# A change to a kernel

A Trainium2 kernel in raw Bass. Each change is traced through the code before it is run; then its result is given, and at the end why.

## The inputs

From the reference program:

~~~python
kernel_name = 'mk_macaron_d1_jaxref_r8_58b2b0'
~~~

The reference program's inputs, by name, type and shape:

~~~text
L0_attn_x: float32 [32, 256, 128]
L0_attn_Wq: float32 [128, 128]
L0_attn_bq: float32 [128]
L0_attn_Wk: float32 [128, 128]
L0_attn_bk: float32 [128]
L0_attn_Wv: float32 [128, 128]
L0_attn_bv: float32 [128]
L0_attn_gamma: float32 [128]
L0_attn_beta: float32 [128]
L0_ffn_k0: bool [256, 512]
L0_ffn_k1: bool [512, 512]
L0_ffn_k2: bool [512, 128]
L0_ffn_s0: float32 []
L0_ffn_s1: float32 []
L0_ffn_s2: float32 []
~~~

## The kernel

This version passes the check below. Parts that the changes do not touch are left out, as marked.

~~~python
import numpy as np
from contextlib import ExitStack
import concourse.bass as bass
from concourse import mybir
from concourse.alu_op_type import AluOpType as ALU
F32 = mybir.dt.float32
F16 = mybir.dt.float16
U8 = mybir.dt.uint8
ACT = mybir.ActivationFunctionType
AX = mybir.AxisListType
RMAX = bass.bass_isa.ReduceOp.max
P = 128
SEQ = 256
TILE = 512
TT = TILE // P
HEADS, HD = 16, 8
GROUPS, LANES = 4, 4
ROWS = 32
PARTS = 3
SLOTS = PARTS + 1
CTX_ROWS = ROWS // 2
V_COLS = ROWS + CTX_ROWS
UNITS = 32
PAIRS = UNITS // 2
HALF = 16
HB = 8
MAXES = HB // 2
HIDDEN = 512
KC = HIDDEN // P
EPS = 1e-5
XN_SCALE = 2.0 ** 8
W0_UNIT = 0.5
W1_UNIT = 2.0 ** -8
Q_MAX = 2.0 ** 13
M_UNIT = 2.0 ** -14
FFN_OUT = 0.5 * 2 * 2 / (XN_SCALE * W0_UNIT / 2 * W1_UNIT)
PACE_ZERO = {5 + piece * 25 // 14: piece for piece in range(15)}
PACE_FIRST = {int(30 * ((piece - 1) / 13) ** 0.8): piece for piece in range(1, 15)}
PACE_SECOND = {4 + piece * 26 // 14: piece for piece in range(15)}
PACE_LAST = {3 + piece: piece for piece in range(15)}
MISC = [("CT0", 4), ("LNT", 9), ("Q", 12), ("K", 15), ("CT1", 18), ("V", 31)]
AT = dict(MISC)
AT_ZERO = {"LNT": 2, "Q": 4, "K": 6, "V": 8}
AT_CONTEXT_LAST = (0, 3, 5, 7, 8)
AT_LAST = {"CT0": 3, "CT1": 9}
AT_MAX = (10, 17, 25, 2)
PREP_USES = ("LNT", "Q", "K", "V")
Z_USES = 10
Q_SPREADS = PARTS + 1
SPREADS = Q_SPREADS + PARTS
SPREADS_FIRST = 4
WARM_UP = 16
AT_STATS_PREP, AT_STATS_B, AT_STATS_A = 6, 7, 26
AT_STATS_TAIL = (12, 21)
AT_STATS_TAIL_LAST, AT_STATS_A_LAST, AT_STATS_A_PACED = (8, 11), 15, 29
FFN_IN = {2: 0, 3: 1, 4: 2, 5: 3}
FFN_MID = ((6, 0, 2), (7, 2, 4), (8, 4, 8), (9, 8, 11), (10, 11, 14), (11, 14, 16))
FFN_MID_DONE = {7: 0, 8: 1, 10: 2, 11: 3}
FFN_RESIDUAL = 14
class Iteration:
    def __init__(self, t, par, cur=True, prev=True, prep=True, ffn_a=None, ffn_b=None,
                 next_a=None, misc_base=None, load=True, pace=None):
        self.t, self.par, self.cur, self.prev, self.prep = t, par, cur, prev, prep
        self.ffn_a, self.ffn_b = ffn_a, ffn_b
        self.pace = pace
        self.load = load
        self.next_a = next_a
        names = [n for n, _ in MISC if
                 (n in PREP_USES and prep) or (n in ("CT0", "CT1") and prev)]
        self.misc = {n: misc_base + i for i, n in enumerate(names)}
def macaron_layer(nc, x, wq, bq, wk, bk, wv, bv, gamma, beta, k0, k1, k2, s0, s1, s2, out):
    tokens = x.shape[0] * x.shape[1]
    TILES = tokens // TILE
    x_flat = x.rearrange("n s d -> (n s d)")
    out_flat = out.rearrange("n s d -> (n s d)")
    with ExitStack() as ctx:
        def sb(name, shape, dt=F32):
            return ctx.enter_context(nc.sbuf_tensor(name, shape, dt))
        def bank(name):
            return ctx.enter_context(nc.psum_tensor(name, [P, TILE], F32))
        def sem(name):
            return ctx.enter_context(nc.semaphore(name))
        ident = sb("ident", [P, P])
        ident16 = sb("ident16", [P, P], F16)
        lane_order = sb("lane_order", [P, P])
        k0_raw = sb("k0_raw", [P, 2, HIDDEN], U8)
        k1_raw = sb("k1_raw", [P, KC, HIDDEN], U8)
        k2_raw = sb("k2_raw", [P, KC, P], U8)
        w0 = sb("w0", [P, HIDDEN], F16)
        w0_diff = sb("w0_diff", [P, HIDDEN], F16)
        w1 = sb("w1", [P, KC, HIDDEN], F16)
        w2 = sb("w2", [P, KC, P], F16)
# ... lines 93 to 111 left out
        v_unscale = sb("v_unscale", [P, 1])
        wt_hi = sb("wt_hi", [P, 3, P], F16)
        wt_lo = sb("wt_lo", [P, 3, P], F16)
        gamma_b = sb("gamma_b", [P, P])
        beta_b = sb("beta_b", [P, P])
        bv_b = sb("bv_b", [P, P])
        minus_half = sb("minus_half", [P, TT])
        plus_half = sb("plus_half", [P, 3])
        eps = sb("eps", [P, TT])
        x0 = sb("x0", [P, TT, P])
        x1 = [sb(f"x1_{i}", [P, TT, P]) for i in range(2)]
        x2 = [sb(f"x2_{i}", [P, TT, P]) for i in range(2)]
        x3 = sb("x3", [P, TT, P])
        ffn_bn = sb("ffn_bn", [P, TT, 6])
        ffn_mv = sb("ffn_mv", [P, TT, 2])
        ffn_xc = sb("ffn_xc", [P, TT, P])
        ffn_ve = sb("ffn_ve", [P, TT])
        ffn_rs = sb("ffn_rs", [P, TT])
        ffn_xn = sb("ffn_xn", [P, TT, P])
        ffn_hi = sb("ffn_hi", [P, 9, TILE], F16)
        ffn_lo = sb("ffn_lo", [P, 9, TILE], F16)
        att_bn = sb("att_bn", [P, TT, 6])
        att_mv = sb("att_mv", [P, TT, 2])
        att_xc = sb("att_xc", [P, TT, P])
        att_ve = sb("att_ve", [P, TT])
        att_rs = sb("att_rs", [P, TT])
        att_xn = [sb(f"att_xn{i}", [P, TT, P]) for i in range(2)]
        att_hi = sb("att_hi", [P, TILE], F16)
        att_lo = sb("att_lo", [P, TILE], F16)
        qk_hi = [sb(f"{n}_hi", [P, TILE], F16) for n in "qk"]
        qk_lo = [sb(f"{n}_lo", [P, TILE], F16) for n in "qk"]
        q_rows = [sb(f"q_rows{i}", [P, GROUPS, TILE], F16) for i in range(2)]
        k_rows = [sb(f"k_rows{i}", [P, GROUPS, TILE], F16) for i in range(2)]
        v_cols = [sb(f"v_cols{i}", [P, TT, HEADS, V_COLS]) for i in range(2)]
        row_max = [sb(f"row_max{i}", [P, 2 * LANES, 2]) for i in range(2)]
        max_unit = sb("max_unit", [P, 2 * LANES, 2])
        max_scaled = sb("max_scaled", [P, 2 * LANES, 2])
        max_parts = sb("max_parts", [P, 2 * LANES, 2, 2], F16)
        max_rows = sb("max_rows", [4 * LANES, SEQ], F16)
        no_max = sb("no_max", [P, TILE], F16)
        probs = [sb(f"probs{i}", [P, LANES, TILE]) for i in range(2)]
        ctx_t = sb("ctx_t", [P, GROUPS, SEQ])
        den = sb("den", [P, 2, HEADS])
# ... lines 155 to 164 left out
        x1_beta = [sb(f"x1_beta{i}", [P, TT, P]) for i in range(2)]
        ps_z = [bank(f"ps_z{i}") for i in range(2)]
        ps_s = ctx.enter_context(nc.psum_tensor("ps_s", [P, 2, TILE], F32))
        ps_t = ctx.enter_context(nc.psum_tensor("ps_t", [P, 2, TILE], F32))
# ... lines 169 to 173 left out
        s_tile1 = sem("tile1_loaded")
        s_x0 = sem("x0_loaded")
        s_out = sem("out_stored")
        s_const = sem("consts_made")
        s_vfill = [sem(f"v_cols{i}_filled") for i in range(2)]
        s_kfill = [sem(f"k_rows{i}_filled") for i in range(2)]
        s_setd = sem("setup_vector")
        s_setp = sem("setup_pool")
        s_wt = sem("wt_transposed")
        s_wthi = sem("wt_hi_made")
        s_w1 = sem("w1_made")
        f_bn, f_mv, f_rs, f_xn = sem("ffn_bn_done"), sem("ffn_mv_done"), sem("ffn_rstd_steps"), sem("ffn_xn_done")
        z_full, z_hi, z_free = sem("z_full"), sem("z_hi_made"), sem("z_free")
        a_bn, a_mv, a_rs, a_xn = sem("att_bn_done"), sem("att_mv_done"), sem("att_rstd_steps"), sem("att_xn_done")
        m_full, m_hi, m_free = sem("misc_full"), sem("misc_hi_made"), sem("misc_free")
        mt_full, mt_free = sem("max_transposed"), sem("max_copied")
        s_spread = sem("rows_spread")
        s_full, s_max = sem("scores_full"), sem("max_done")
        s_mscaled = sem("max_scaled")
        s_mparts = sem("max_parts_made")
        s_mrows = sem("max_rows_placed")
        t_full, s_exp = sem("shifted_scores_full"), sem("exp_done")
        c_full, c_free = sem("context_full"), sem("context_copied")
        s_den = sem("den_inverted")
        s_y = sem("att_y_done")
        t_bn, t_mv, t_rs = sem("tail_bn_done"), sem("tail_mv_done"), sem("tail_rstd_steps")
# ... lines 200 to 202 left out
        def full(t, r):
            return Iteration(t, r, ffn_a=2 * t, ffn_b=2 * t + 1, next_a=2 * t + 2, misc_base=6 * t + 2)
        head = [Iteration(0, 0, prev=False, ffn_b=2, misc_base=4, load=False, pace=PACE_ZERO),
                Iteration(1, 1, ffn_b=3, next_a=4, misc_base=8)]
        LOOP_FROM, LOOP_TO = 2, TILES - 2
        T = TILES
        tail = [Iteration(T - 2, 0, ffn_a=2 * (T - 2), next_a=2 * (T - 2) + 1, misc_base=6 * (T - 2) + 2, pace=PACE_FIRST),
                Iteration(T - 1, 1, prep=False, ffn_a=2 * (T - 2) + 1, next_a=2 * (T - 2) + 2,
                          misc_base=6 * (T - 1) + 2, pace=PACE_SECOND),
                Iteration(T, 0, cur=False, prep=False, ffn_a=2 * (T - 2) + 2,
                          next_a=2 * (T - 2) + 3, misc_base=6 * (T - 1) + 4, pace=PACE_LAST)]
        LAST_FFN = 2 * T - 1
        assert (LOOP_TO - LOOP_FROM) % 2 == 0 and LOOP_FROM % 2 == 0
        def run(eng, steps):
            for it in head:
                steps(it)
            for t in range(LOOP_FROM, LOOP_TO):
                steps(full(t, t % 2))
            for it in tail:
                steps(it)
        CONST_IDENT, CONST_NORM = 4, 10
        SETD_W0, SETD_FFN, SETD_SQUARES, SETD_BOUND, SETD_FIT, SETD_ALL = 7, 11, 13, 15, 19, 24
        AT_WT, AT_WT_HI, AT_WT_LO = 11, 12, 13
        FIRST = {3: "LNT", 4: "Q", 5: "K", 6: "V"}
        def first_ffn(tile):
            return tile if isinstance(tile, int) and tile <= 3 else 2 * tile - 3
        def at(it, name):
            return (AT_LAST if not it.cur else AT if it.prev else AT_ZERO)[name]
# ... lines 231 to 244 left out
        def ffn_rests(it, s):
            if s:
                return ffn_work(it, s - 1)
            return [] if it.ffn_a is None or it.pace and 0 in it.pace.values() else [(it.ffn_a, True, 0)]
        def softmax_pairs(it, s):
            if not it.cur:
                return it.t - 1, 1 - it.par, (HALF // 2 + s,) if s < HALF // 2 else ()
            if s % 2:
                return it.t, it.par, ()
            if s < HALF:
                return it.t - 1, 1 - it.par, ((s + HALF) // 2,) if it.prev else ()
            return it.t, it.par, ((s - HALF) // 2,)
        def contexts(it, s):
            if not it.cur:
                return it.t - 1, 1 - it.par, (AT_CONTEXT_LAST.index(s) + 3,) if s in AT_CONTEXT_LAST else ()
            if s <= HALF + 1:
                return it.t - 1, 1 - it.par, (s // LANES + 3,) if it.prev and s % LANES == 1 else ()
            return it.t, it.par, ((s - HALF - 5) // LANES,) if s in (21, 25, 29) else ()
        def pair_of(p):
            return p // (PAIRS // 2), p // 2 % GROUPS, 2 * (p % 2)
        def softmax_lane(p):
            return 2 - 2 * (p % 2)
        def at_least(eng, s, n):
            if not isinstance(n, int) or n > 0:
                eng.wait_ge(s, n)
        block = ctx.enter_context(nc.Block())
        @block.sync
        def _(sp):
            def start_of(t):
                return t * (TILE * P) if isinstance(t, int) else sp.snap(t * (TILE * P))
            def tile_rows(flat, start):
                return flat[bass.ds(start, TILE * P)].rearrange("(b p a d) -> p b a d", b=2, p=P, a=2)
            def load_x(start):
                sp.dma_start(x0[:].rearrange("p (b a) d -> p b a d", b=2), tile_rows(x_flat, start)).then_inc(s_x0, 16)
            def store_x3(start):
                sp.dma_start(tile_rows(out_flat, start), x3[:].rearrange("p (b a) d -> p b a d", b=2)).then_inc(s_out, 16)
            def spread(par, lo, hi):
                for n in range(lo, hi):
                    if n < Q_SPREADS:
                        src = (qk_hi[0], qk_hi[0], qk_lo[0], no_max)[n]
                        sp.dma_start(q_rows[par][n::SLOTS, :, :], src[:]).then_inc(s_spread, 16)
                    else:
                        part = n - Q_SPREADS
                        sp.dma_start(k_rows[par][part::SLOTS, :, :],
                                     (qk_lo if part == 1 else qk_hi)[1][:]).then_inc(s_spread, 16)
            def place_max(t, par, hb):
                sp.wait_ge(mt_free, 4 * t + hb + 1)
                b, g0 = hb // 2, 2 * (hb % 2)
                sp.dma_start(q_rows[par][PARTS::ROWS // 2, g0:g0 + 2, b * SEQ:(b + 1) * SEQ],
                             max_rows[:]).then_inc(s_mrows, 16)
            load_x(start_of(0))
            for i, scale in enumerate((s0, s1, s2)):
                sp.dma_start(s_raw[:, i:i + 1], scale.partition_broadcast(P)).then_inc(s_ffn_in, 16)
            for dst, src in ((k0_raw, k0), (k1_raw, k1), (k2_raw, k2)):
                sp.dma_start(dst[:], src.rearrange("(c p) n -> p c n", p=P)).then_inc(s_ffn_in, 16)
            for i, w in enumerate((wq, wk, wv)):
                sp.dma_start(w_raw[:, i, :], w).then_inc(s_proj_in, 16)
            for i, b in enumerate((bq, bk, bv)):
                sp.dma_start(b_raw[:, i:i + 1], b.rearrange("(n a) -> n a", a=1)).then_inc(s_proj_in, 16)
            sp.dma_start(x3[:].rearrange("p (b a) d -> p b a d", b=2), tile_rows(x_flat, start_of(1))).then_inc(s_tile1, 16)
            for dst, src in ((gamma_b, gamma), (beta_b, beta), (bv_b, bv)):
                sp.dma_start(dst[:], src.partition_broadcast(P)).then_inc(s_norm_in, 16)
            sp.wait_ge(z_free, Z_USES)
            load_x(start_of(2))
            sp.wait_ge(m_free, 2)
            sp.wait_ge(s_const, CONST_NORM)
            spread(0, 0, Q_SPREADS)
            sp.wait_ge(s_kfill[1], 1)
            def steps(it):
                t, par = it.t, it.par
                if it.ffn_b is not None and it.load:
                    start = start_of(t + 2)
                    sp.wait_ge(z_free, Z_USES * (first_ffn(t + 1) + 1))
                    load_x(start)
                if it.prev:
                    place_max(t - 1, 1 - par, 3)
                if it.cur and it.prev:
                    place_max(t, par, 0)
                if it.ffn_a is not None and not it.pace:
                    start = start_of(t - 2)
                    sp.wait_ge(z_free, Z_USES * it.ffn_a + Z_USES)
                    store_x3(start)
                if it.prep:
                    sp.wait_ge(m_free, it.misc["K"] + 1)
                    if it.prev:
                        sp.wait_ge(t_full, PAIRS * t + 1)
                    spread(1 - par, 0, SPREADS_FIRST if it.prev else SPREADS)
                if it.cur and not it.prev:
                    place_max(t, par, 0)
                if it.cur:
                    place_max(t, par, 1)
                if it.prep and it.prev:
                    spread(1 - par, SPREADS_FIRST, SPREADS)
                if it.cur:
                    place_max(t, par, 2)
                if it.ffn_a is not None and it.pace:
                    start = start_of(t - 2)
                    sp.wait_ge(z_free, Z_USES * it.ffn_a + Z_USES)
                    store_x3(start)
            run(sp, steps)
            sp.wait_ge(z_free, Z_USES * (LAST_FFN + 1))
            store_x3(start_of(TILES - 1))
            sp.wait_ge(s_out, 16 * TILES)
        @block.gpsimd
        def _(pool):
            g = nc.gpsimd
            g.memset(ident[:], 0.0).then_inc(s_const, 1)
            g.memset(ident16[:], 0.0).then_inc(s_const, 1)
            pool.wait_ge(s_const, 2)
            for m in (ident, ident16):
                g.affine_select(out=m[:], in_=m[:], compare_op=ALU.not_equal, fill=1.0, base=0,
                                pattern=[[-1, P]], channel_multiplier=1).then_inc(s_const, 1)
            g.memset(minus_half[:], -0.5).then_inc(s_const, 1)
            g.memset(plus_half[:], 0.5).then_inc(s_const, 1)
            g.memset(eps[:], EPS).then_inc(s_const, 1)
            g.memset(max_unit[:], M_UNIT).then_inc(s_const, 1)
            g.memset(no_max[:], 0.0).then_inc(s_const, 1)
            pool.wait_ge(s_const, CONST_IDENT)
            for j in range(LANES):
                last = g.tensor_copy(lane_order[:].rearrange("p (j i x e) -> p j i x e", j=LANES, x=2, e=2)[:, j],
                                     ident[:].rearrange("p (x j e i) -> p j i x e", x=2, j=LANES, e=2)[:, j])
            last.then_inc(s_const, 1)
            g.memset(k_rows[0][:], -1.0 / M_UNIT).then_inc(s_kfill[0], 1)
            def normalize(dst, src, mv, xc, ve, rs, n, steps_done, k, done):
                shape = [P, n, P]
                g.tensor_tensor(ve[:], mv[:, :, 1], eps[:, 0:n], ALU.add).then_inc(steps_done, 1)
                g.tensor_tensor(xc[:], src, mv[:, :, 0:1].broadcast_to(shape), ALU.subtract)
                pool.wait_ge(steps_done, k + 1)
                g.tensor_tensor(rs[:], ve[:], minus_half[:, 0:n], ALU.pow).then_inc(steps_done, 1)
                pool.wait_ge(steps_done, k + 2)
                g.tensor_tensor(dst, xc[:], rs[:].unsqueeze(2).broadcast_to(shape), ALU.mult).then_inc(done, 1)
            def ffn_norm(f, src):
                at_least(pool, z_full, Z_USES * f - (Z_USES - 1))
                pool.wait_ge(f_mv, f + 1)
                normalize(ffn_xn[:], src[:], ffn_mv, ffn_xc, ffn_ve, ffn_rs, TT, f_rs, 2 * f, f_xn)
            def att_norm(t, par):
                pool.wait_ge(a_mv, t + 1)
                normalize(att_xn[par][:], x1[par][:], att_mv, att_xc, att_ve, att_rs, TT, a_rs, 2 * t, a_xn)
            def split_max(t, hb):
                n = 4 * t + hb
                pool.wait_ge(s_max, MAXES * (n + 1))
                at_least(pool, mt_full, n)
                g.tensor_tensor(max_scaled[:], row_max[hb % 2][:], max_unit[:], ALU.mult)
                g.tensor_tensor(max_parts[:, :, 0, :], row_max[hb % 2][:], max_unit[:], ALU.mult).then_inc(s_mscaled, 1)
                pool.wait_ge(s_mscaled, n + 1)
                g.tensor_tensor(max_parts[:, :, 1, :], max_scaled[:], max_parts[:, :, 0, :],
                                ALU.subtract).then_inc(s_mparts, 1)
            def tail_y(t, b, par, use):
                pool.wait_ge(s_base, t + 1)
                pool.wait_ge(m_free, use + 1)
                g.tensor_tensor(att_y[:], ctx_n[:], xn_bv[par][:, 2 * b:2 * b + 2, :], ALU.add).then_inc(s_y, 1)
            def tail_norm(t, b, par):
                n = 2 * t + b
                pool.wait_ge(t_mv, n + 1)
                normalize(tail_n[:], att_y[:], tail_mv, tail_xc, tail_ve, tail_rs, 2, t_rs, 2 * n, t_n)
                pool.wait_ge(t_n, 2 * n + 1)
                g.tensor_tensor(tail_g[:], tail_n[:], gamma_b[:].unsqueeze(1).broadcast_to([P, 2, P]),
                                ALU.mult).then_inc(t_n, 1)
                pool.wait_ge(t_n, 2 * n + 2)
                g.tensor_tensor(x2[par][:, 2 * b:2 * b + 2, :], tail_g[:], x1_beta[par][:, 2 * b:2 * b + 2, :],
                                ALU.add).then_inc(s_x2, 1)
            def tail_base(t, par):
                at_least(pool, s_x2, 2 * (t - 1))
                g.tensor_tensor(x1_beta[par][:], x1[par][:], beta_b[:].unsqueeze(1).broadcast_to([P, TT, P]), ALU.add)
                g.tensor_tensor(xn_bv[par][:], att_xn[par][:], bv_b[:].unsqueeze(1).broadcast_to([P, TT, P]),
                                ALU.add).then_inc(s_base, 1)
            pool.wait_ge(s_const, CONST_NORM)
            ffn_norm(0, x0)
            pool.wait_ge(s_setd, SETD_SQUARES)
            g.tensor_tensor(w_norm[:], w_bound[:], plus_half[:], ALU.pow).then_inc(s_setp, 1)
            pool.wait_ge(s_setd, SETD_BOUND)
            g.partition_all_reduce(w_most[:], w_inv[:], P, RMAX).then_inc(s_setp, 1)
            ffn_norm(1, x3)
            att_norm(0, 0)
            g.memset(k_rows[1][:], -1.0 / M_UNIT).then_inc(s_kfill[1], 1)
            g.memset(v_cols[1][:], 0.0).then_inc(s_vfill[1], 1)
            pool.wait_ge(s_vfill[1], 1)
            g.memset(v_cols[1][:, :, :, HD:HD + 1], 1.0).then_inc(s_vfill[1], 1)
            pool.wait_ge(s_norm_in, 16 * 3)
            def steps(it):
                t, par = it.t, it.par
# ... lines 426 to 442 left out
                    tail_y(t - 1, 1, 1 - par, it.misc["CT1"])
                    tail_norm(t - 1, 1, 1 - par)
                if it.cur:
                    split_max(t, 2)
                if it.next_a is not None:
                    ffn_norm(it.next_a, x2[1 - par])
            run(pool, steps)
        @block.tensor
        def _(pe):
            def bank_of(use):
                return ps_z[use % 2]
            def ffn_transpose(f):
                at_least(pe, z_free, Z_USES * f - 1)
                pe.wait_ge(f_xn, f + 1)
                for i in range(TT):
                    last = pe.transpose(bank_of(0)[:, i * P:(i + 1) * P], ffn_xn[:, i, :], ident[:])
                last.then_inc(z_full, 1)
            def ffn_in(f, m):
                pe.wait_ge(z_free, Z_USES * f + 1 + max(0, m - 1))
                o = bank_of(1 + m)
                pe.matmul(o[:], w0[:, m * P:(m + 1) * P], ffn_hi[:, 0, :], start=True, stop=False)
                pe.matmul(o[:], w0[:, m * P:(m + 1) * P], ffn_lo[:, 0, :], start=False, stop=True).then_inc(z_full, 1)
            def ffn_mid(f, n):
                m, k = n // KC, n % KC
                o = bank_of(5 + m)
                pe.wait_ge(z_free, Z_USES * f + max(2 + k, 4 + m))
                w = w1[:, k, m * P:(m + 1) * P]
                pe.matmul(o[:], w, ffn_hi[:, 1 + k, :], start=(k == 0), stop=False)
                last = pe.matmul(o[:], w, ffn_lo[:, 1 + k, :], start=False, stop=(k == KC - 1))
                if k == KC - 1:
                    last.then_inc(z_full, 1)
            def ffn_out(f, i, k):
                o = bank_of(9)[:, i * P:(i + 1) * P]
                if i == 0:
                    pe.wait_ge(z_free, Z_USES * f + max(6 + k, 8))
                pe.matmul(o, ffn_hi[:, 5 + k, i * P:(i + 1) * P], w2[:, k, :], start=(i == 0 and k == 0),
                          stop=False)
                last = pe.matmul(o, ffn_lo[:, 5 + k, i * P:(i + 1) * P], w2[:, k, :], start=False,
                                 stop=(i == TT - 1 and k == KC - 1))
                if i == TT - 1 and k == KC - 1:
                    last.then_inc(z_full, 1)
            def ffn_piece(f, s):
                if s == 0:
                    ffn_transpose(f)
                elif s in FFN_IN:
                    ffn_in(f, FFN_IN[s])
                for at, lo, hi in FFN_MID:
                    if s == at:
                        for n in range(lo, hi):
                            ffn_mid(f, n)
                for k in {12: (0, 1), 13: (2,), 14: (3,)}.get(s, ()):
                    for i in range(TT):
                        ffn_out(f, i, k)
            def misc_wait(use):
                at_least(pe, m_free, use)
            def att_transpose(t, par, use):
                misc_wait(use)
                pe.wait_ge(a_xn, t + 1)
                for i in range(TT):
                    last = pe.transpose(ps_m[:, i * P:(i + 1) * P], att_xn[par][:, i, :], ident[:])
                last.then_inc(m_full, 1)
            def project(w, use):
                misc_wait(use)
                n = 0
                for ww in (wt_hi, wt_lo):
                    for xx in (att_hi, att_lo):
                        last = pe.matmul(ps_m[:], ww[:, w, :], xx[:], start=(n == 0), stop=(n == 3))
                        n += 1
                last.then_inc(m_full, 1)
            def project_v(use):
                misc_wait(use)
                for i in range(TT):
                    n = 0
                    for xx in (att_hi, att_lo):
                        for ww in (wt_hi, wt_lo):
                            last = pe.matmul(ps_m[:, i * P:(i + 1) * P], xx[:, i * P:(i + 1) * P], ww[:, 2, :],
                                             start=(n == 0), stop=(n == 3))
                            n += 1
                last.then_inc(m_full, 1)
            def scores_wait(t, p):
                n = PAIRS * t + p
                if p == 0:
                    pe.wait_ge(s_spread, 16 * SPREADS * (t + 1))
                at_least(pe, s_max, n)
            def scores(par, p, i, a):
                b, g, j = pair_of(p)
                r = slice(ROWS * (j + i), ROWS * (j + i + 1))
                c = b * SEQ + a * P
                return pe.matmul(ps_s[:, i, a * SEQ:(a + 1) * SEQ], q_rows[par][r, g, c:c + P],
                                 k_rows[par][r, g, b * SEQ:(b + 1) * SEQ], start=True, stop=True)
            def shifted_wait(t, p):
                if p % (HB // 2) == 0:
                    pe.wait_ge(s_mrows, 16 * (4 * t + p // (HB // 2) + 1))
                at_least(pe, s_exp, PAIRS * t + p)
            def shifted(par, p, i, a):
                b, g, _ = pair_of(p)
                j = softmax_lane(p) + i
                r = slice(ROWS * j, ROWS * (j + 1))
                c = b * SEQ + a * P
                return pe.matmul(ps_t[:, i, a * SEQ:(a + 1) * SEQ], k_rows[par][r, g, c:c + P],
                                 q_rows[par][r, g, b * SEQ:(b + 1) * SEQ], start=True, stop=True)
# ... lines 544 to 561 left out
            def context(t, par, grp):
# ... lines 563 to 565 left out
                if g % 2 == 0:
                    at_least(pe, c_free, GROUPS * t + grp // 2)
                    last_tile = isinstance(t, int) and t == TILES - 1
                    pe.wait_ge(mt_free, 4 * t + (min(4, 2 + grp // 2) if last_tile else 2 + grp // 2))
                for a in range(2):
                    v = v_cols[par][:, 2 * b + a].rearrange("p h c -> p (h c)")
# ... lines 572 to 577 left out
            def context_transpose(t, b, use):
                misc_wait(use)
                pe.wait_ge(c_free, GROUPS * t + 2 * (b + 1))
                for a in range(2):
                    for pair in range(2):
                        c = (2 * a + pair) * P
                        last = pe.transpose(ps_m[:, c:c + P], ctx_t[:, 2 * b + pair, a * P:(a + 1) * P], ident[:])
                last.then_inc(m_full, 1)
            def max_transpose(t, hb):
                at_least(pe, c_free, GROUPS * t + hb - 1)
                at_least(pe, mt_free, 4 * t + hb)
                pe.wait_ge(s_mparts, 4 * t + hb + 1)
                for a in range(2):
                    last = pe.transpose(ps_c[:].bitcast(F16)[0:4 * LANES, 2 * SEQ + a * P:2 * SEQ + (a + 1) * P],
                                        max_parts[:, a * LANES:(a + 1) * LANES].rearrange("p j c g -> p (j c g)"),
                                        ident16[:])
                last.then_inc(mt_full, 1)
            def project_weights():
                pe.wait_ge(s_setd, SETD_FIT)
                for i, order in enumerate((lane_order, lane_order, ident)):
                    pe.matmul(ps_c[:, i * P:(i + 1) * P], w_fit[:, i, :], order[:], start=True, stop=True)
                for i in range(2):
                    last = pe.matmul(ps_c[:, 3 * P + i:3 * P + i + 1], lane_order[:], b_raw[:, i:i + 1],
                                     start=True, stop=True)
                last.then_inc(s_wt, 1)
# ... lines 603 to 625 left out
            def steps(it):
                t, par = it.t, it.par
                for s in range(UNITS):
# ... lines 629 to 634 left out
                    if it.prev:
                        if s == (AT_MAX[3] if it.cur else 1):
                            max_transpose(t - 1, 3)
                        for b in range(2):
# ... lines 639 to 649 left out
                        if s == at(it, "K"):
                            project(1, it.misc["K"])
                        if s == at(it, "V"):
                            project_v(it.misc["V"])
            run(pe, steps)
            for s in range(16):
                ffn_piece(LAST_FFN, s)
        @block.scalar
        def _(act):
            a_ = nc.scalar
            def z_split(f, use):
                act.wait_ge(z_full, Z_USES * f + use + 1)
                a_.activation(ffn_hi[:, use, :], ps_z[use % 2][:], ACT.Relu if use else ACT.Copy,
                              scale=1.0 if use else XN_SCALE).then_inc(z_hi, 1)
            def ffn_piece(f, s):
                if s == 0:
                    z_split(f, 0)
                elif s in FFN_IN:
                    z_split(f, 1 + FFN_IN[s])
                elif s in FFN_MID_DONE:
                    z_split(f, 5 + FFN_MID_DONE[s])
            def att_split(use):
                act.wait_ge(m_full, use + 1)
                a_.activation(att_hi[:], ps_m[:], ACT.Copy, scale=XN_SCALE).then_inc(m_hi, 1)
            def qk_split(w, use):
                act.wait_ge(m_full, use + 1)
                a_.activation(qk_hi[w][:], ps_m[:], ACT.Identity, bias=b_fit[:, w:w + 1]).then_inc(m_hi, 1)
            def v_copy(t, par, use):
                act.wait_ge(m_full, use + 1)
                at_least(act, c_full, 2 * GROUPS * (t - 1))
                a_.activation(v_cols[par][:].rearrange("p t h c -> p (t h) c")[:, :, 0:HD],
                              ps_m[:].rearrange("p (n i) -> p n i", i=HD), ACT.Copy,
                              scale=v_unscale[:, 0:1]).then_inc(m_free, 1)
            def exps(t, p):
                grp = p // 2
                act.wait_ge(t_full, PAIRS * t + p + 1)
                if p % 2 == 0:
                    at_least(act, c_full, 2 * GROUPS * t + grp - 1)
                j = softmax_lane(p)
                a_.activation(probs[grp % 2][:, j:j + 2, :], ps_t[:], ACT.Exp,
                              scale=score_scale[:, 0:1]).then_inc(s_exp, 1)
            def copy_max(t, hb):
                act.wait_ge(mt_full, 4 * t + hb + 1)
                at_least(act, s_mrows, 16 * (4 * t + hb))
                a_.activation(max_rows[:], ps_c[:].bitcast(F16)[0:4 * LANES, 2 * SEQ:3 * SEQ], ACT.Copy).then_inc(mt_free, 1)
            def context_copy(t, grp):
                if grp % 2:
                    act.wait_ge(c_full, 2 * GROUPS * t + grp + 1)
                    a_.activation(ctx_t[:, grp // 2, :], ps_c[:, 0:SEQ], ACT.Copy).then_inc(c_free, 1)
            ffn_piece(0, 0)
            act.wait_ge(s_setd, SETD_W0)
            a_.activation(w1[:], k1_raw[:], ACT.Identity, bias=w1_scale[:, 1:2], scale=w1_scale[:, 0:1]).then_inc(s_w1, 1)
            for s in range(1, 16):
                ffn_piece(0, s)
                if s == AT_WT_HI:
                    act.wait_ge(s_wt, 1)
                    a_.activation(wt_hi[:].rearrange("p i n -> p (i n)"), ps_c[:, 0:3 * P], ACT.Copy).then_inc(s_wthi, 1)
            act.wait_ge(s_setd, SETD_ALL)
            for s in range(16):
# ... lines 709 to 719 left out
                elif s == 7:
                    act.wait_ge(m_free, 3)
                    act.wait_ge(s_kfill[0], 1)
                    for part in range(PARTS):
                        a_.dma_start(k_rows[0][part::SLOTS, :, :],
                                     (qk_lo if part == 1 else qk_hi)[1][:]).then_inc(s_spread, 16)
            act.wait_ge(s_vfill[1], 2)
            def steps(it):
# ... lines 728 to 754 left out
        def _(dve):
            v = nc.vector
            done = [0]
            def step(ins):
                done[0] += 1
                ins.then_inc(s_setd, 1)
            def so_far():
                dve.wait_ge(s_setd, done[0])
# ... lines 763 to 781 left out
            def setup_squares():
                dve.wait_ge(s_proj_in, 16 * 6)
                step(v.tensor_tensor(w_sq[:], w_raw[:], w_raw[:], ALU.mult))
                so_far()
                step(v.tensor_reduce(w_bound[:], w_sq[:], AX.X, ALU.add))
                assert done[0] == SETD_SQUARES
            def setup_bound():
                step(v.scalar_tensor_tensor(out=b_abs[:], in0=b_raw[:], scalar=-1.0, in1=b_raw[:], op0=ALU.mult, op1=ALU.max))
                so_far()
                dve.wait_ge(s_setp, 1)
                step(v.scalar_tensor_tensor(out=w_inv[:], in0=w_norm[:], scalar=float(P) ** 0.5, in1=b_abs[:],
                                            op0=ALU.mult, op1=ALU.add))
                assert done[0] == SETD_BOUND
            def setup_fit():
# ... lines 796 to 799 left out
                so_far()
                step(v.tensor_scalar(w_factor[:], w_inv[:], Q_MAX, None, ALU.mult))
                so_far()
                for i in range(3):
                    last = v.tensor_scalar(w_fit[:, i, :], w_raw[:, i, :], w_factor[:, i:i + 1], 1.0 / XN_SCALE,
                                           ALU.mult, ALU.mult)
                step(last)
                assert done[0] == SETD_FIT
            def setup_projections():
                step(v.tensor_scalar(score_tmp[:], w_norm[:, 0:1], w_norm[:, 1:2], Q_MAX ** -2, ALU.mult, ALU.mult))
                so_far()
                step(v.tensor_scalar(score_scale[:], score_tmp[:], float(1.0 / np.sqrt(HD)), None, ALU.mult))
                step(v.tensor_scalar(v_unscale[:], w_norm[:, 2:3], 1.0 / Q_MAX, None, ALU.mult))
                dve.wait_ge(s_wthi, 1)
                step(v.tensor_tensor(b_fit[:, 0:2], ps_c[:, 3 * P:3 * P + 2], w_factor[:, 0:2], ALU.mult))
                step(v.tensor_tensor(wt_lo[:].rearrange("p i n -> p (i n)"), ps_c[:, 0:3 * P],
                                     wt_hi[:].rearrange("p i n -> p (i n)"), ALU.subtract))
                assert done[0] == SETD_ALL
                so_far()
            def stats(src, bn, n, bn_done):
                for i in range(n):
                    last = v.bn_stats(bn[:, i, :], src[:, i, :])
                last.then_inc(bn_done, 1)
            def mean_var(bn, mv, n, mv_done):
                for i in range(n):
                    last = v.bn_aggr(mv[:, i, :], bn[:, i, :])
                last.then_inc(mv_done, 1)
            def ffn_stats(src):
                stats(src, ffn_bn, TT, f_bn)
            def ffn_mean_var(f):
                mean_var(ffn_bn, ffn_mv, TT, f_mv)
            def ffn_mean_var_wait(f):
                at_least(dve, f_xn, f)
                dve.wait_ge(f_bn, f + 1)
            def z_rest(f, use):
                dve.wait_ge(z_hi, 9 * f + use + 1)
                if use:
                    v.scalar_tensor_tensor(out=ffn_lo[:, use, :], in0=ps_z[use % 2][:], scalar=0.0,
                                           in1=ffn_hi[:, use, :], op0=ALU.max, op1=ALU.subtract).then_inc(z_free, 1)
                else:
                    v.scalar_tensor_tensor(out=ffn_lo[:, 0, :], in0=ps_z[0][:], scalar=XN_SCALE,
                                           in1=ffn_hi[:, 0, :], op0=ALU.mult, op1=ALU.subtract).then_inc(z_free, 1)
            def ffn_residual(f, src, dst, stored=None, based=None):
                dve.wait_ge(z_full, Z_USES * f + Z_USES)
                if based is not None:
                    dve.wait_ge(s_base, based)
                if stored is not None:
                    at_least(dve, s_out, 16 * stored)
                v.scalar_tensor_tensor(out=dst[:].rearrange("p t d -> p (t d)"), in0=ps_z[1][:],
                                       scalar=ffn_scale[:, 0:1], in1=src[:].rearrange("p t d -> p (t d)"),
                                       op0=ALU.mult, op1=ALU.add).then_inc(z_free, 1)
            def ffn_piece(f, s, src, dst, stored=None, based=None):
                if s == 0:
                    z_rest(f, 0)
                elif s in FFN_IN:
                    z_rest(f, 1 + FFN_IN[s])
                elif s in FFN_MID_DONE:
                    z_rest(f, 5 + FFN_MID_DONE[s])
                elif s == FFN_RESIDUAL:
                    ffn_residual(f, src, dst, stored, based)
            def att_stats(par, f):
                dve.wait_ge(z_free, Z_USES * (f + 1))
                stats(x1[par], att_bn, TT, a_bn)
            def att_mean_var_wait(t):
                at_least(dve, a_xn, t)
                dve.wait_ge(a_bn, t + 1)
            def att_rest(t):
                dve.wait_ge(m_hi, 3 * t + 1)
                v.scalar_tensor_tensor(out=att_lo[:], in0=ps_m[:], scalar=XN_SCALE, in1=att_hi[:],
                                       op0=ALU.mult, op1=ALU.subtract).then_inc(m_free, 1)
            def qk_rest(t, w):
                dve.wait_ge(m_hi, 3 * t + 2 + w)
                v.scalar_tensor_tensor(out=qk_lo[w][:], in0=ps_m[:], scalar=b_fit[:, w:w + 1], in1=qk_hi[w][:],
                                       op0=ALU.add, op1=ALU.subtract).then_inc(m_free, 1)
            def row_maxima(t, p):
                b, g, j = pair_of(p)
                hb = p // (HB // 2)
                dve.wait_ge(s_full, PAIRS * t + p + 1)
                if p % (HB // 2) == 0:
                    at_least(dve, s_mparts, 4 * t + hb - 1)
                v.tensor_reduce(row_max[hb % 2][:].rearrange("p (a l) e -> p l a e", a=2)[:, j:j + 2, :, g % 2],
                                ps_s[:].rearrange("p l (a k) -> p l a k", a=2), AX.X, ALU.max).then_inc(s_max, 1)
            def contexts_by_head():
                return ps_m[:].rearrange("p (a h r) -> p a h r", a=2, r=CTX_ROWS)
            def context_den(t, b, use):
                dve.wait_ge(m_full, use + 1)
                v.reciprocal(den[:], contexts_by_head()[:, :, :, HD]).then_inc(s_den, 1)
            def context_norm(t, b):
                dve.wait_ge(s_den, 2 * t + b + 1)
                at_least(dve, s_y, 2 * t + b)
                v.tensor_tensor(ctx_n[:].rearrange("p a (h i) -> p a h i", i=HD), contexts_by_head()[:, :, :, 0:HD],
                                den[:].unsqueeze(3).broadcast_to([P, 2, HEADS, HD]), ALU.mult).then_inc(m_free, 1)
            def tail_stats(t, b):
                dve.wait_ge(s_y, 2 * t + b + 1)
                stats(att_y, tail_bn, 2, t_bn)
# ... lines 895 to 996 left out
NAMES = ["L0_attn_x", "L0_attn_Wq", "L0_attn_bq", "L0_attn_Wk", "L0_attn_bk", "L0_attn_Wv", "L0_attn_bv",
         "L0_attn_gamma", "L0_attn_beta", "L0_ffn_k0", "L0_ffn_k1", "L0_ffn_k2", "L0_ffn_s0", "L0_ffn_s1", "L0_ffn_s2"]
def kernel(**inputs):
# ... lines 1000 to 1003 left out
    for name in NAMES:
# ... lines 1005 to 1008 left out
        args.append(nc.dram_tensor(name, a.shape, mybir.dt.from_np(a.dtype), kind="ExternalInput").ap())
    shape = inputs["L0_attn_x"].shape
    args.append(nc.dram_tensor("y", shape, F32, kind="ExternalOutput").ap())
# ... lines 1012 to 1015 left out
~~~

## The check

Each version is built for the chip and then run in the instruction-level simulator with its race detector on. The run must end, and the outputs must be finite and agree with the reference within bounds. A version can fail by a data race, a semaphore race, a deadlock, NaN or inf, wrong values, a read of memory that it has not written, or a refusal by the build. The simulator fills memory that was never written with NaN and refuses most reads of bytes that still belong to an earlier tile.

## Change 1, to the kernel above

~~~diff
--- before.py
+++ after.py
@@ -46,6 +46,7 @@
 AT_MAX = (10, 17, 25, 2)
 PREP_USES = ("LNT", "Q", "K", "V")
 Z_USES = 10
+Z_FREES = 9
 Q_SPREADS = PARTS + 1
 SPREADS = Q_SPREADS + PARTS
 SPREADS_FIRST = 4
@@ -128,8 +129,11 @@
         ffn_ve = sb("ffn_ve", [P, TT])
         ffn_rs = sb("ffn_rs", [P, TT])
         ffn_xn = sb("ffn_xn", [P, TT, P])
-        ffn_hi = sb("ffn_hi", [P, 9, TILE], F16)
-        ffn_lo = sb("ffn_lo", [P, 9, TILE], F16)
+        ffn_xh = sb("ffn_xh", [P, TT, P], F16)
+        ffn_xl = sb("ffn_xl", [P, TT, P], F16)
+        ffn_x = sb("ffn_x", [P, 2, TILE], F16)
+        ffn_hi = sb("ffn_hi", [P, 8, TILE], F16)
+        ffn_lo = sb("ffn_lo", [P, 8, TILE], F16)
         att_bn = sb("att_bn", [P, TT, 6])
         att_mv = sb("att_mv", [P, TT, 2])
         att_xc = sb("att_xc", [P, TT, P])
@@ -183,7 +187,9 @@
         s_wthi = sem("wt_hi_made")
         s_w1 = sem("w1_made")
         f_bn, f_mv, f_rs, f_xn = sem("ffn_bn_done"), sem("ffn_mv_done"), sem("ffn_rstd_steps"), sem("ffn_xn_done")
+        f_split = sem("ffn_xn_split_steps")
         z_full, z_hi, z_free = sem("z_full"), sem("z_hi_made"), sem("z_free")
+        z_in = sem("ffn_x_transposed")
         a_bn, a_mv, a_rs, a_xn = sem("att_bn_done"), sem("att_mv_done"), sem("att_rstd_steps"), sem("att_xn_done")
         m_full, m_hi, m_free = sem("misc_full"), sem("misc_hi_made"), sem("misc_free")
         mt_full, mt_free = sem("max_transposed"), sem("max_copied")
@@ -304,7 +310,7 @@
             sp.dma_start(x3[:].rearrange("p (b a) d -> p b a d", b=2), tile_rows(x_flat, start_of(1))).then_inc(s_tile1, 16)
             for dst, src in ((gamma_b, gamma), (beta_b, beta), (bv_b, bv)):
                 sp.dma_start(dst[:], src.partition_broadcast(P)).then_inc(s_norm_in, 16)
-            sp.wait_ge(z_free, Z_USES)
+            sp.wait_ge(z_free, Z_FREES)
             load_x(start_of(2))
             sp.wait_ge(m_free, 2)
             sp.wait_ge(s_const, CONST_NORM)
@@ -314,7 +320,7 @@
                 t, par = it.t, it.par
                 if it.ffn_b is not None and it.load:
                     start = start_of(t + 2)
-                    sp.wait_ge(z_free, Z_USES * (first_ffn(t + 1) + 1))
+                    sp.wait_ge(z_free, Z_FREES * (first_ffn(t + 1) + 1))
                     load_x(start)
                 if it.prev:
                     place_max(t - 1, 1 - par, 3)
@@ -322,7 +328,7 @@
                     place_max(t, par, 0)
                 if it.ffn_a is not None and not it.pace:
                     start = start_of(t - 2)
-                    sp.wait_ge(z_free, Z_USES * it.ffn_a + Z_USES)
+                    sp.wait_ge(z_free, Z_FREES * it.ffn_a + Z_FREES)
                     store_x3(start)
                 if it.prep:
                     sp.wait_ge(m_free, it.misc["K"] + 1)
@@ -339,10 +345,10 @@
                     place_max(t, par, 2)
                 if it.ffn_a is not None and it.pace:
                     start = start_of(t - 2)
-                    sp.wait_ge(z_free, Z_USES * it.ffn_a + Z_USES)
+                    sp.wait_ge(z_free, Z_FREES * it.ffn_a + Z_FREES)
                     store_x3(start)
             run(sp, steps)
-            sp.wait_ge(z_free, Z_USES * (LAST_FFN + 1))
+            sp.wait_ge(z_free, Z_FREES * (LAST_FFN + 1))
             store_x3(start_of(TILES - 1))
             sp.wait_ge(s_out, 16 * TILES)
         @block.gpsimd
@@ -374,9 +380,19 @@
                 pool.wait_ge(steps_done, k + 2)
                 g.tensor_tensor(dst, xc[:], rs[:].unsqueeze(2).broadcast_to(shape), ALU.mult).then_inc(done, 1)
             def ffn_norm(f, src):
+                shape = [P, TT, P]
                 at_least(pool, z_full, Z_USES * f - (Z_USES - 1))
                 pool.wait_ge(f_mv, f + 1)
-                normalize(ffn_xn[:], src[:], ffn_mv, ffn_xc, ffn_ve, ffn_rs, TT, f_rs, 2 * f, f_xn)
+                g.tensor_scalar(ffn_ve[:], ffn_mv[:, :, 1], EPS, XN_SCALE ** -2, ALU.add, ALU.mult).then_inc(f_rs, 1)
+                g.tensor_tensor(ffn_xc[:], src[:], ffn_mv[:, :, 0:1].broadcast_to(shape), ALU.subtract).then_inc(f_split, 1)
+                pool.wait_ge(f_rs, 2 * f + 1)
+                g.tensor_tensor(ffn_rs[:], ffn_ve[:], minus_half[:, 0:TT], ALU.pow).then_inc(f_rs, 1)
+                pool.wait_ge(f_rs, 2 * f + 2)
+                pool.wait_ge(f_split, 3 * f + 1)
+                g.tensor_tensor(ffn_xn[:], ffn_xc[:], ffn_rs[:].unsqueeze(2).broadcast_to(shape), ALU.mult).then_inc(f_split, 1)
+                g.tensor_tensor(ffn_xh[:], ffn_xc[:], ffn_rs[:].unsqueeze(2).broadcast_to(shape), ALU.mult).then_inc(f_split, 1)
+                pool.wait_ge(f_split, 3 * f + 3)
+                g.tensor_tensor(ffn_xl[:], ffn_xn[:], ffn_xh[:], ALU.subtract).then_inc(f_xn, 1)
             def att_norm(t, par):
                 pool.wait_ge(a_mv, t + 1)
                 normalize(att_xn[par][:], x1[par][:], att_mv, att_xc, att_ve, att_rs, TT, a_rs, 2 * t, a_xn)
@@ -452,32 +468,35 @@
             def bank_of(use):
                 return ps_z[use % 2]
             def ffn_transpose(f):
-                at_least(pe, z_free, Z_USES * f - 1)
+                at_least(pe, z_free, Z_FREES * f - 1)
                 pe.wait_ge(f_xn, f + 1)
-                for i in range(TT):
-                    last = pe.transpose(bank_of(0)[:, i * P:(i + 1) * P], ffn_xn[:, i, :], ident[:])
+                for part, xx in enumerate((ffn_xh, ffn_xl)):
+                    for i in range(TT):
+                        c = part * TILE + i * P
+                        last = pe.transpose(bank_of(0)[:].bitcast(F16)[:, c:c + P], xx[:, i, :], ident16[:])
                 last.then_inc(z_full, 1)
             def ffn_in(f, m):
-                pe.wait_ge(z_free, Z_USES * f + 1 + max(0, m - 1))
+                pe.wait_ge(z_in, f + 1)
+                at_least(pe, z_free, Z_FREES * f + max(0, m - 1))
                 o = bank_of(1 + m)
-                pe.matmul(o[:], w0[:, m * P:(m + 1) * P], ffn_hi[:, 0, :], start=True, stop=False)
-                pe.matmul(o[:], w0[:, m * P:(m + 1) * P], ffn_lo[:, 0, :], start=False, stop=True).then_inc(z_full, 1)
+                pe.matmul(o[:], w0[:, m * P:(m + 1) * P], ffn_x[:, 0, :], start=True, stop=False)
+                pe.matmul(o[:], w0[:, m * P:(m + 1) * P], ffn_x[:, 1, :], start=False, stop=True).then_inc(z_full, 1)
             def ffn_mid(f, n):
                 m, k = n // KC, n % KC
                 o = bank_of(5 + m)
-                pe.wait_ge(z_free, Z_USES * f + max(2 + k, 4 + m))
+                pe.wait_ge(z_free, Z_FREES * f + max(1 + k, 3 + m))
                 w = w1[:, k, m * P:(m + 1) * P]
-                pe.matmul(o[:], w, ffn_hi[:, 1 + k, :], start=(k == 0), stop=False)
-                last = pe.matmul(o[:], w, ffn_lo[:, 1 + k, :], start=False, stop=(k == KC - 1))
+                pe.matmul(o[:], w, ffn_hi[:, k, :], start=(k == 0), stop=False)
+                last = pe.matmul(o[:], w, ffn_lo[:, k, :], start=False, stop=(k == KC - 1))
                 if k == KC - 1:
                     last.then_inc(z_full, 1)
             def ffn_out(f, i, k):
                 o = bank_of(9)[:, i * P:(i + 1) * P]
                 if i == 0:
-                    pe.wait_ge(z_free, Z_USES * f + max(6 + k, 8))
-                pe.matmul(o, ffn_hi[:, 5 + k, i * P:(i + 1) * P], w2[:, k, :], start=(i == 0 and k == 0),
+                    pe.wait_ge(z_free, Z_FREES * f + max(5 + k, 7))
+                pe.matmul(o, ffn_hi[:, 4 + k, i * P:(i + 1) * P], w2[:, k, :], start=(i == 0 and k == 0),
                           stop=False)
-                last = pe.matmul(o, ffn_lo[:, 5 + k, i * P:(i + 1) * P], w2[:, k, :], start=False,
+                last = pe.matmul(o, ffn_lo[:, 4 + k, i * P:(i + 1) * P], w2[:, k, :], start=False,
                                  stop=(i == TT - 1 and k == KC - 1))
                 if i == TT - 1 and k == KC - 1:
                     last.then_inc(z_full, 1)
@@ -659,8 +678,10 @@
             a_ = nc.scalar
             def z_split(f, use):
                 act.wait_ge(z_full, Z_USES * f + use + 1)
-                a_.activation(ffn_hi[:, use, :], ps_z[use % 2][:], ACT.Relu if use else ACT.Copy,
-                              scale=1.0 if use else XN_SCALE).then_inc(z_hi, 1)
+                if use:
+                    a_.activation(ffn_hi[:, use - 1, :], ps_z[use % 2][:], ACT.Relu).then_inc(z_hi, 1)
+                else:
+                    a_.activation(ffn_x[:].rearrange("p c n -> p (c n)"), ps_z[0][:].bitcast(F16), ACT.Copy).then_inc(z_in, 1)
             def ffn_piece(f, s):
                 if s == 0:
                     z_split(f, 0)
@@ -832,13 +853,9 @@
                 at_least(dve, f_xn, f)
                 dve.wait_ge(f_bn, f + 1)
             def z_rest(f, use):
-                dve.wait_ge(z_hi, 9 * f + use + 1)
-                if use:
-                    v.scalar_tensor_tensor(out=ffn_lo[:, use, :], in0=ps_z[use % 2][:], scalar=0.0,
-                                           in1=ffn_hi[:, use, :], op0=ALU.max, op1=ALU.subtract).then_inc(z_free, 1)
-                else:
-                    v.scalar_tensor_tensor(out=ffn_lo[:, 0, :], in0=ps_z[0][:], scalar=XN_SCALE,
-                                           in1=ffn_hi[:, 0, :], op0=ALU.mult, op1=ALU.subtract).then_inc(z_free, 1)
+                dve.wait_ge(z_hi, 8 * f + use)
+                v.scalar_tensor_tensor(out=ffn_lo[:, use - 1, :], in0=ps_z[use % 2][:], scalar=0.0,
+                                       in1=ffn_hi[:, use - 1, :], op0=ALU.max, op1=ALU.subtract).then_inc(z_free, 1)
             def ffn_residual(f, src, dst, stored=None, based=None):
                 dve.wait_ge(z_full, Z_USES * f + Z_USES)
                 if based is not None:
@@ -849,16 +866,14 @@
                                        scalar=ffn_scale[:, 0:1], in1=src[:].rearrange("p t d -> p (t d)"),
                                        op0=ALU.mult, op1=ALU.add).then_inc(z_free, 1)
             def ffn_piece(f, s, src, dst, stored=None, based=None):
-                if s == 0:
-                    z_rest(f, 0)
-                elif s in FFN_IN:
+                if s in FFN_IN:
                     z_rest(f, 1 + FFN_IN[s])
                 elif s in FFN_MID_DONE:
                     z_rest(f, 5 + FFN_MID_DONE[s])
                 elif s == FFN_RESIDUAL:
                     ffn_residual(f, src, dst, stored, based)
             def att_stats(par, f):
-                dve.wait_ge(z_free, Z_USES * (f + 1))
+                dve.wait_ge(z_free, Z_FREES * (f + 1))
                 stats(x1[par], att_bn, TT, a_bn)
             def att_mean_var_wait(t):
                 at_least(dve, a_xn, t)
~~~

### Trace

1. Hunks in order.
   - `Z_FREES = 9` is added beside `Z_USES = 10`.
   - `ffn_xh`, `ffn_xl` (fp16 [P,4,128]) and `ffn_x` (fp16 [P,2,512]) are added. `ffn_hi` and `ffn_lo` shrink from 9 to 8 slices.
   - Semaphores `f_split` and `z_in` are added.
   - The sync queue's `z_free` waits move from multiples of 10 to multiples of 9.
   - `ffn_norm` on Pool is written out, with a scaled rstd and an fp16 split.
   - PE: `ffn_transpose` does eight fp16 transposes into `ps_z[0]`. `ffn_in`, `ffn_mid` and `ffn_out` get new waits and indices.
   - ACT: `z_split` use 0 becomes a copy of the bank into `ffn_x`, incrementing `z_in`. Other uses write slice `use - 1`.
   - DVE: `z_rest` loses use 0 and waits `8 * f + use`. `ffn_piece` at s=0 does nothing. `att_stats` waits on multiples of 9.

2. Counts per FFN. `z_full` gets 1 from the transposes, 4 from `ffn_in`, 4 from `ffn_mid` (k=3 only) and 1 from `ffn_out`, so 10, and `Z_USES` remains right for it. `z_hi` gets one per use 1..8, so 8. `z_free` gets 8 from `z_rest` and 1 from `ffn_residual`, so 9. `z_in` gets 1. After use u (1..8) of FFN f, `z_hi` is 8f+u, which matches `dve.wait_ge(z_hi, 8 * f + use)`. For f=1, use=1 the wait is 9, one beyond the 8 that FFN 0 leaves.

3. Can the transposes overwrite a bank still being read? `ps_z[0]` holds uses 0, 2, 4, 6, 8. `at_least(pe, z_free, Z_FREES * f - 1)` gives 8 for f=1, meaning uses 1..8 of FFN 0 were read by DVE. Each DVE read had waited for ACT's read through `z_hi`. For f=3 the wait is 26 = 18+8. Use 9 sits in bank 1, so the residual may still run there. The bank is free of both readers.

4. `ffn_in` has two waits. m=0 writes bank 1, last held by use 9 of f-1, and `Z_FREES * f` covers it: 9 for f=1, nothing at f=0. m=1 writes bank 0, last read by ACT's copy, and `pe.wait_ge(z_in, f + 1)` covers it. m=2 reuses use 1's bank with 9f+1, and m=3 reuses use 2's with 9f+2. The removed DVE read of use 0 had been the only thing between `ffn_hi[:,0]`/`ffn_lo[:,0]` and PE. Both parts now come from one ACT instruction, so one semaphore covers both halves of `ffn_x`.

5. `ffn_mid` k reads slice k, made by use 1+k, and needs 9f+1+k. Output use 5+m reuses the bank of use 3+m and needs 9f+3+m. `max(1 + k, 3 + m)` is both: m=0,k=3 gives 4, and m=3,k=0 gives 6. `ffn_out` k reads slice 4+k, made by use 5+k, and its bank 1 was last use 7: `max(5 + k, 7)` gives 7,7,7,8. The highest slice is 7, inside eight. The lowest written is `use - 1` = 0.

6. Could a slice be overwritten for f+1 while PE still reads it for f? ACT writes slice 0 of f+1 after `z_full` reaches 10(f+1)+2. The increments come from PE instructions issued after every matmul of f, and the tensor-engine page states that matmuls start and complete in program order. For `ffn_x` the gate is `z_full` >= 10(f+1)+1, raised by the last transpose, after all `ffn_in` matmuls of f. Both closed.

7. Pool, first trip f=0. `ffn_ve` completes: `f_rs` 1. `ffn_xc`: `f_split` 1. Pool waits `f_rs` 1, makes `ffn_rs` (2), then waits 2 and `f_split` 1. `ffn_xn` and `ffn_xh` bring it to 3; Pool waits 3 and makes `ffn_xl`, raising `f_xn` to 1. At f=1 the waits are 3, 4 for `f_rs` and 4, 6 for `f_split`, and the starting values were 2 and 3. No other increment of the printed code touches `f_split`, and nothing issued later can satisfy an earlier wait.

8. Is `ffn_xh` visible to PE, which waits only on `f_xn`? `ffn_xh` completed before Pool passed `f_split` 3f+3, and `ffn_xl`, which raises `f_xn`, was issued after. Reuse at f+1 is gated by `z_full` >= 10(f+1)-9 = 10f+1, the eighth transpose of f. That transpose waited on `f_xn` f+1, so `ffn_xl`'s read of `ffn_xn` is finished too. DVE rewrites `ffn_mv` only after `f_xn` >= f, past both readers.

9. Identity operand: `ident16` is completed by its `affine_select` on `s_const`. Pool waits `CONST_NORM` before `ffn_norm(0, x0)`, and the count is 2+2+5+1 = 10. The chain through `f_xn` makes it ready for PE.

10. Shapes and legality. `ps_z[0]` as fp16 is [P,1024]; columns `part * TILE + i * P` run 0..1023, exactly 2 KiB, one bank. The PSUM page says a 2-byte transpose writes paired slots and never accumulates. Every run here has 128 elements at an even start, so every element lands at its own address, and clearing bits does not clear the earlier transposes' data. Input, identity and output are all fp16, as in `max_transpose`. ACT may read PSUM at any dtype; 1024 elements in, 1024 out through `"p c n -> p (c n)"`. Pool touches only SBUF, and its `tensor_scalar` has two fp32 immediates in the order used on DVE. The fp32-minus-fp16 into fp16 form matches `split_max`.

11. Values: `(var + EPS) * 2^-16` to the power -0.5 is 256 * rstd, so `ffn_xn` carries `XN_SCALE`, and the ACT copy no longer scales. A normalized value of 128 features is at most about 11.3, times 256 is about 2900, inside fp16. High half plus low half reproduces the former pair. Token order inside `ffn_x[:, part]` is `i * P`, unchanged, so w0 contracts over features as before.

12. Sync queue: `load_x(start_of(2))` waits 9, the residual of FFN 0, after `x0`'s last use. Store waits such as `Z_FREES * it.ffn_a + Z_FREES` name the residual of that FFN; the last is 9*(LAST_FFN+1). `ffn_stats` and `att_stats` keep their meaning, since 9(f+1) is the residual.

13. Deadlock: removing `z_rest(f, 0)` only removes a DVE wait. PE's `ffn_in` needs `z_in`, from ACT at its s=0, which needs only the transpose. The former wait 10f+1 already demanded the earlier residual, so 9f adds nothing. No new cycle shows.

14. Space: the slices give back 2 KiB, and the new tensors take 4 KiB. Growth is 2 KiB per partition; the printed large tensors come to well under 160 KiB, so the sum is not pursued. `steps`, `ffn_work` and the setup parts are partly left out; any call of `z_rest` or count in them is not judged.

15. Weighing: every renumbered wait was matched to the producer it means. The riskiest access is PE's m=1 matmul overwriting `ps_z[0]` after ACT's copy, closed by `pe.wait_ge(z_in, f + 1)`. Next is the read of `ffn_xh`, closed by the `f_split` 3f+3 wait. The forecast is that the version passes, with residual risk in unseen lines and Pool's two-operation `tensor_scalar`.

Verdict before the run: it passes the check (chance of passing: 88 in 100).

### Result

The version passed the check. It also gave the right result on a Trainium2 chip.

## Why change 1 passed

A near version failed with a semaphore race:

~~~text
SemaphoreRace: Activation (I-10201) increments semaphore 123:z_free from 10 to 11 and is not ordered after SP (I-70)'s wait for it >= 10, which can be met by DVE (I-11949) (incremented it to 10) and also by this update: on hardware the wait may pass after either.
~~~

From that version to this one (the hunks that bear on the fault; 6 others are left out):

~~~diff
--- before.py
+++ after.py
@@ -47,4 +47,5 @@
 PREP_USES = ("LNT", "Q", "K", "V")
 Z_USES = 10
+Z_FREES = 9
 Q_SPREADS = PARTS + 1
 SPREADS = Q_SPREADS + PARTS
@@ -189,4 +190,5 @@
         f_split = sem("ffn_xn_split_steps")
         z_full, z_hi, z_free = sem("z_full"), sem("z_hi_made"), sem("z_free")
+        z_in = sem("ffn_x_transposed")
         a_bn, a_mv, a_rs, a_xn = sem("att_bn_done"), sem("att_mv_done"), sem("att_rstd_steps"), sem("att_xn_done")
         m_full, m_hi, m_free = sem("misc_full"), sem("misc_hi_made"), sem("misc_free")
@@ -309,5 +311,5 @@
             for dst, src in ((gamma_b, gamma), (beta_b, beta), (bv_b, bv)):
                 sp.dma_start(dst[:], src.partition_broadcast(P)).then_inc(s_norm_in, 16)
-            sp.wait_ge(z_free, Z_USES)
+            sp.wait_ge(z_free, Z_FREES)
             load_x(start_of(2))
             sp.wait_ge(m_free, 2)
@@ -467,5 +469,5 @@
                 return ps_z[use % 2]
             def ffn_transpose(f):
-                at_least(pe, z_free, Z_USES * f - 1)
+                at_least(pe, z_free, Z_FREES * f - 1)
                 pe.wait_ge(f_xn, f + 1)
                 for part, xx in enumerate((ffn_xh, ffn_xl)):
@@ -475,5 +477,6 @@
                 last.then_inc(z_full, 1)
             def ffn_in(f, m):
-                pe.wait_ge(z_free, Z_USES * f + 1 + max(0, m - 1))
+                pe.wait_ge(z_in, f + 1)
+                at_least(pe, z_free, Z_FREES * f + max(0, m - 1))
                 o = bank_of(1 + m)
                 pe.matmul(o[:], w0[:, m * P:(m + 1) * P], ffn_x[:, 0, :], start=True, stop=False)
@@ -679,5 +682,5 @@
                     a_.activation(ffn_hi[:, use - 1, :], ps_z[use % 2][:], ACT.Relu).then_inc(z_hi, 1)
                 else:
-                    a_.activation(ffn_x[:].rearrange("p c n -> p (c n)"), ps_z[0][:].bitcast(F16), ACT.Copy).then_inc(z_free, 1)
+                    a_.activation(ffn_x[:].rearrange("p c n -> p (c n)"), ps_z[0][:].bitcast(F16), ACT.Copy).then_inc(z_in, 1)
             def ffn_piece(f, s):
                 if s == 0:
~~~

The easiest break was the meaning of `z_free`. `at_least(pe, z_free, Z_FREES * f - 1)` lets FFN 1's transposes start at 8, before FFN 0's residual has raised the ninth. ACT's copy of use 0 then needs only `z_full`, so it is not ordered with that residual.

The passing version gives that copy its own semaphore, `.then_inc(z_in, 1)`, and PE waits `pe.wait_ge(z_in, f + 1)`. All nine `z_free` increments per FFN are then DVE's: eight from `z_rest`, one from `ffn_residual`. So 9 can only mean that the residual is done.

In the near version the copy ended in `.then_inc(z_free, 1)`, and the transposes waited for 9 of 10. FFN 0's residual (likely DVE I-11949) and FFN 1's copy (likely Activation I-10201) could each be the tenth. SP's wait for >= 10, likely the one before `load_x(start_of(2))`, could pass on the copy while the residual still read `x0`. The message states the rule: a wait must not be one that another, unordered update can also meet.

The trace in hindsight. The forecast was right. Steps 2 and 12 decided it: 8 + 1 increments make 9, and 9 names FFN 0's residual. Neither asked which engines raise `z_free`, and that is what separates the two versions; step 3 came near, noting that "the residual may still run" when the transposes start. Step 13 is false in "only removes a DVE wait": the removed `z_rest(f, 0)` also wrote `ffn_lo[:, 0, :]` and raised `z_free` once, which is why the count falls from 10 to 9. The riskiest access named, the m=1 matmul after ACT's copy, is a real one and is closed by `z_in`. The result settles step 15's doubts, Pool's two-operation `tensor_scalar` and the left-out lines of `steps` and `ffn_work`.

To carry over. When a buffer release moves from one engine to another, check whether its increment joins a semaphore still raised by the first engine. If the two increments are unordered, a threshold that either of them can meet no longer names one producer, even when the totals agree.
